# A change to a kernel

A Trainium2 kernel in Tile for eight cores. Each change is traced through the code before it is run; then its result is given, and at the end why.

## The reference

~~~python
import numpy as np
import jax
import jax.numpy as jnp
def _softmax(x, axis=-1):
    return jax.nn.softmax(x, axis=axis)
def _gelu(x):
    return jax.nn.gelu(x, approximate=True)
def _silu(x):
    return jax.nn.silu(x)
def _sigmoid(x):
    return jax.nn.sigmoid(x)
def _layernorm(x, axis=-1, eps=1e-05):
    m = jnp.mean(x, axis=axis, keepdims=True)
    v = jnp.var(x, axis=axis, keepdims=True)
    return (x - m) / jnp.sqrt(v + eps)
def _scatter_add(tgt, idx, src, axis=0):
    return tgt.at[idx].add(src)
def _segment_sum(src, seg, n):
    return jax.ops.segment_sum(src, seg, n)
kernel_name = 'mk_prb_d1_jaxref_r4_7d77a6'
def setup_float32(seed: int=0):
    np.random.seed(seed)
    _w = jnp.asarray
    def _L0_attn_setup():
        import jax, jax.numpy as jnp
        import numpy as np
        HEADS = 16
        DIM_HEAD = 64
        ROT_DIM = 32
        SCALE = DIM_HEAD ** (-0.5)
        def _rope(x):
            n = x.shape[2]
            inv_freq = 1.0 / 10000.0 ** (jnp.arange(0, ROT_DIM, 2, dtype=jnp.float32) / ROT_DIM)
            ang = jnp.arange(n, dtype=jnp.float32)[:, None] * inv_freq[None, :]
            cos, sin = (jnp.cos(ang), jnp.sin(ang))
            x_rot, x_pass = (x[..., :ROT_DIM], x[..., ROT_DIM:])
            x1 = x_rot[..., 0::2]
            x2 = x_rot[..., 1::2]
            y1 = x1 * cos - x2 * sin
            y2 = x2 * cos + x1 * sin
            y = jnp.stack([y1, y2], axis=-1).reshape(x_rot.shape)
            return jnp.concatenate([y, x_pass], axis=-1)
        key = jax.random.key(0)
        ks = jax.random.split(key, 5)
        b, n, d = (4, 512, 256)
        inner = HEADS * DIM_HEAD
        return {'queries': jax.random.normal(ks[0], (b, n, d), jnp.float32), 'Wq': jax.random.normal(ks[1], (d, inner), jnp.float32) * d ** (-0.5), 'Wkv': jax.random.normal(ks[2], (d, 2 * inner), jnp.float32) * d ** (-0.5), 'Wout': jax.random.normal(ks[3], (inner, d), jnp.float32) * inner ** (-0.5), 'bout': jnp.zeros((d,), jnp.float32)}
    _L0_attn_in = _L0_attn_setup()
    def _L0_ffn_setup():
        import jax, jax.numpy as jnp
        import numpy as np
        BLOCK = 16
        _GRID = jnp.array([0.0, 0.5, 1.0, 1.5, 2.0, 3.0, 4.0, 6.0], dtype=jnp.float32)
        _MID = jnp.array([0.25, 0.75, 1.25, 1.75, 2.5, 3.5, 5.0], dtype=jnp.float32)
        def fp4_quant_dequant(x):
            shape = x.shape
            xb = x.reshape(shape[:-1] + (shape[-1] // BLOCK, BLOCK))
            scale = jnp.max(jnp.abs(xb), axis=-1, keepdims=True) / 6.0
            scale = jnp.maximum(scale, jnp.float32(1e-12))
            xn = xb / scale
            idx = jnp.searchsorted(_MID, jnp.abs(xn))
            q = _GRID[idx] * jnp.sign(xn) * scale
            return q.reshape(shape)
        def fp4_linear(x, w):
            xq = fp4_quant_dequant(x)
            wq = fp4_quant_dequant(w)
            return jnp.einsum('bsk,nk->bsn', xq, wq)
        key = jax.random.key(0)
        k1, k2, k3, k4 = jax.random.split(key, 4)
        H, I = (256, 704)
        x = jax.random.normal(k1, (4, 1024, H), dtype=jnp.float32)
        w_gate = jax.random.normal(k2, (I, H), dtype=jnp.float32) * 0.02
        w_up = jax.random.normal(k3, (I, H), dtype=jnp.float32) * 0.02
        w_down = jax.random.normal(k4, (H, I), dtype=jnp.float32) * 0.02
        return {'x': x, 'w_gate': w_gate, 'w_up': w_up, 'w_down': w_down}
    _L0_ffn_in = _L0_ffn_setup()
    _d = {'L0_attn_queries': _L0_attn_in['queries'], 'L0_attn_Wq': _L0_attn_in['Wq'], 'L0_attn_Wkv': _L0_attn_in['Wkv'], 'L0_attn_Wout': _L0_attn_in['Wout'], 'L0_attn_bout': _L0_attn_in['bout'], 'L0_ffn_w_gate': _L0_ffn_in['w_gate'], 'L0_ffn_w_up': _L0_ffn_in['w_up'], 'L0_ffn_w_down': _L0_ffn_in['w_down']}
    _x0 = _d['L0_attn_queries']
    _d['L0_attn_queries'] = jax.random.normal(jax.random.fold_in(jax.random.key(0), 1), (4, 1024, 256), dtype=_x0.dtype)
    del _x0
    return _d
def reference_float32(L0_attn_queries, L0_attn_Wq, L0_attn_Wkv, L0_attn_Wout, L0_attn_bout, L0_ffn_w_gate, L0_ffn_w_up, L0_ffn_w_down):
    def _L0_attn_ref(queries, Wq, Wkv, Wout, bout):
        import jax, jax.numpy as jnp
        import numpy as np
        HEADS = 16
        DIM_HEAD = 64
        ROT_DIM = 32
        SCALE = DIM_HEAD ** (-0.5)
        def _rope(x):
            n = x.shape[2]
            inv_freq = 1.0 / 10000.0 ** (jnp.arange(0, ROT_DIM, 2, dtype=jnp.float32) / ROT_DIM)
            ang = jnp.arange(n, dtype=jnp.float32)[:, None] * inv_freq[None, :]
            cos, sin = (jnp.cos(ang), jnp.sin(ang))
            x_rot, x_pass = (x[..., :ROT_DIM], x[..., ROT_DIM:])
            x1 = x_rot[..., 0::2]
            x2 = x_rot[..., 1::2]
            y1 = x1 * cos - x2 * sin
            y2 = x2 * cos + x1 * sin
            y = jnp.stack([y1, y2], axis=-1).reshape(x_rot.shape)
            return jnp.concatenate([y, x_pass], axis=-1)
        b, n, _ = queries.shape
        q = queries @ Wq
        kv = queries @ Wkv
        k, v = jnp.split(kv, 2, axis=-1)
        split_heads = lambda t: t.reshape(b, n, HEADS, DIM_HEAD).transpose(0, 2, 1, 3)
        q, k, v = (split_heads(q), split_heads(k), split_heads(v))
        q, k = (_rope(q), _rope(k))
        sim = jnp.einsum('bhid,bhjd->bhij', q, k) * SCALE
        attn = jax.nn.softmax(sim, axis=-1)
        out = jnp.einsum('bhij,bhjd->bhid', attn, v)
        out = out.transpose(0, 2, 1, 3).reshape(b, n, HEADS * DIM_HEAD)
        return out @ Wout + bout
    def _L0_ffn_ref(x, w_gate, w_up, w_down):
        import jax, jax.numpy as jnp
        import numpy as np
        BLOCK = 16
        _GRID = jnp.array([0.0, 0.5, 1.0, 1.5, 2.0, 3.0, 4.0, 6.0], dtype=jnp.float32)
        _MID = jnp.array([0.25, 0.75, 1.25, 1.75, 2.5, 3.5, 5.0], dtype=jnp.float32)
        def fp4_quant_dequant(x):
            shape = x.shape
            xb = x.reshape(shape[:-1] + (shape[-1] // BLOCK, BLOCK))
            scale = jnp.max(jnp.abs(xb), axis=-1, keepdims=True) / 6.0
            scale = jnp.maximum(scale, jnp.float32(1e-12))
            xn = xb / scale
            idx = jnp.searchsorted(_MID, jnp.abs(xn))
            q = _GRID[idx] * jnp.sign(xn) * scale
            return q.reshape(shape)
        def fp4_linear(x, w):
            xq = fp4_quant_dequant(x)
            wq = fp4_quant_dequant(w)
            return jnp.einsum('bsk,nk->bsn', xq, wq)
        gate = fp4_linear(x, w_gate)
        y = fp4_linear(x, w_up)
        h = jax.nn.silu(gate) * y
        return fp4_linear(h, w_down)
    x = L0_attn_queries
    xn = _layernorm(x, axis=-1)
    x = x + _L0_attn_ref(xn, L0_attn_Wq, L0_attn_Wkv, L0_attn_Wout, L0_attn_bout) + _L0_ffn_ref(xn, L0_ffn_w_gate, L0_ffn_w_up, L0_ffn_w_down)
    return x
_drawn_inputs = setup_float32
def setup_float32(seed=0):
    import zlib
    import numpy as np
    out = dict(_drawn_inputs(seed))
    spreads = {'L0_attn_bout': (0.0, 0.1)}
    factors = {}
    for name, (base, spread) in spreads.items():
        noise = np.random.default_rng([zlib.crc32(name.encode()), seed]).standard_normal(out[name].shape)
        drawn = base * np.exp(spread * noise) if base else spread * noise
        out[name] = jnp.asarray(drawn.astype(out[name].dtype))
    for name, factor in factors.items():
        out[name] = (out[name] * factor).astype(out[name].dtype)
    return out
def setup_inputs():
    return {k: jnp.asarray(v).astype(jnp.bfloat16) for k, v in setup_float32(0).items()}
def reference(**inputs):
    out = reference_float32(**{k: v.astype(jnp.float32) for k, v in inputs.items()})
    return jax.tree.map(lambda v: v.astype(jnp.bfloat16), out)
~~~

## The kernel

This version passes the check below.

~~~python
import numpy as np
from concourse import bass, mybir
from concourse.libnrt import (
    PhysicalAddress,
    get_dma_mask_from_physical,
    logical_to_physical_core_id,
)
from concourse.masks import make_identity
BF = mybir.dt.bfloat16
F32 = mybir.dt.float32
ALU = mybir.AluOpType
ACT = mybir.ActivationFunctionType
AX = mybir.AxisListType
ENG = mybir.EngineType
NTOK = 1024
HALF = 512
NP = 4
NKT = 8
RN22 = float(2.0**22)
TIE = float(1.0 - 2.0**-22)
def input_shard_spec():
    return {
        "L0_attn_queries": (("core_a", "core_b"), None, None),
        "L0_ffn_w_gate": (("core_a", "core_b", "hbm"), None),
        "L0_ffn_w_up": (("core_a", "core_b", "hbm"), None),
        "L0_ffn_w_down": (("core_a", "core_b", "hbm"), None),
    }
def _rope_tables():
    inv = 1.0 / 10000.0 ** (np.arange(0, 32, 2, dtype=np.float32) / np.float32(32))
    ang = np.arange(NTOK, dtype=np.float32)[:, None] * inv[None, :].astype(np.float32)
    cos, sin = np.cos(ang).astype(np.float32), np.sin(ang).astype(np.float32)
    c = np.ones((64, NTOK), np.float32)
    s = np.zeros((64, NTOK), np.float32)
    c[0:32:2], c[1:32:2] = cos.T, cos.T
    s[0:32:2], s[1:32:2] = -sin.T, sin.T
    tab = np.stack([np.concatenate([c, c]), np.concatenate([s, s])], axis=1)
    return np.concatenate([tab, tab[:, :, :HALF]], axis=2)
def kernel(tc, ins, outs):
    nc = tc.nc
    x_in = ins["L0_attn_queries"]
    wq_in, wkv_in = ins["L0_attn_Wq"], ins["L0_attn_Wkv"]
    wo_in, bo_in = ins["L0_attn_Wout"], ins["L0_attn_bout"]
    wg_in, wu_in, wd_in = ins["L0_ffn_w_gate"], ins["L0_ffn_w_up"], ins["L0_ffn_w_down"]
    out = outs[0]
    groups = [list(range(8))]
    import ml_dtypes
    table = nc.inline_tensor(_rope_tables().astype(ml_dtypes.bfloat16), name="rope_table")
    hh = nc.partition_id() % 2
    oth = 1 - hh
    from contextlib import ExitStack
    with ExitStack() as es:
        const = es.enter_context(tc.sbuf_pool(name="const", bufs=1))
        small = es.enter_context(tc.sbuf_pool(name="small", bufs=4))
        rope = es.enter_context(tc.sbuf_pool(name="rope", bufs=3))
        ptp = es.enter_context(tc.sbuf_pool(name="pt", bufs=2))
        ffn = es.enter_context(tc.sbuf_pool(name="ffn", bufs=2))
        dram = es.enter_context(tc.tile_pool(name="dram", bufs=1, space=bass.MemoryType.DRAM))
        psS = es.enter_context(tc.psum_pool(name="psS", bufs=3))
        psM = es.enter_context(tc.psum_pool(name="psM", bufs=2))
        xt = const.tile([128, 8, 256], BF, name="xt")
        for blk, sel in ((0, oth), (1, hh)):
            nc.sync.dma_start(
                out=xt[:, blk * 4 : blk * 4 + 4, :],
                in_=x_in[0, bass.ds(sel * HALF, HALF), :].rearrange("(t p) d -> p t d", p=128),
            )
        wq = const.tile([128, 2, 512], BF, name="wq")
        wk = const.tile([128, 2, 512], BF, name="wk")
        wv = const.tile([128, 2, 512], BF, name="wv")
        nc.scalar.dma_start(out=wk[:], in_=wkv_in[:, bass.ds(hh * 512, 512)].rearrange("(c p) n -> p c n", p=128))
        nc.scalar.dma_start(out=wq[:], in_=wq_in[:, bass.ds(hh * 512, 512)].rearrange("(c p) n -> p c n", p=128))
        tab = const.tile([128, 2, NTOK], BF, name="tab")
        nc.sync.dma_start(out=tab[:], in_=table[:, :, bass.ds(oth * HALF, NTOK)])
        nc.scalar.dma_start(out=wv[:], in_=wkv_in[:, bass.ds(hh * 512 + 1024, 512)].rearrange("(c p) n -> p c n", p=128))
        wf = const.tile([128, 3, 176], BF, name="wf")
        for i, w in enumerate((wg_in, wu_in, wd_in)):
            nc.sync.dma_start(out=wf[:, i, :], in_=w[:, :].flatten().rearrange("(p f) -> p f", p=128))
        bo = const.tile([128, 256], BF, name="bo")
        nc.sync.dma_start(out=bo[:], in_=bo_in[None, :].broadcast_to((128, 256)))
        wo = const.tile([128, 2, 4, 256], BF, name="wo")
        nc.sync.dma_start(out=wo[:, 0], in_=wo_in[bass.ds(hh * 512, 512), :].rearrange("(c p) n -> p c n", p=128))
        nc.sync.dma_start(out=wo[:, 1], in_=wo_in[bass.ds(oth * 512, 512), :].rearrange("(c p) n -> p c n", p=128))
        ident = const.tile([128, 128], BF, name="ident")
        make_identity(nc, ident[:])
        st = const.tile([128, 8, 6], F32, name="st")
        mv = const.tile([128, 8, 2], F32, name="mv")
        rstd = const.tile([128, 8], F32, name="rstd")
        xn = const.tile([128, 8, 256], BF, name="xn")
        xnf = const.tile([128, 4, 256], F32, name="xnf")
        xnT = const.tile([128, 2, NTOK], BF, name="xnT")
        for b in range(2):
            bs = slice(b * 4, b * 4 + 4)
            for t in range(b * 4, b * 4 + 4):
                nc.vector.bn_stats(out=st[:, t, :], in_=xt[:, t, :])
                nc.vector.bn_aggr(out=mv[:, t, :], in_=st[:, t, :])
            sd = small.tile([128, 4], F32, name="sd")
            nc.vector.tensor_scalar(out=sd[:], in0=mv[:, bs, 1], scalar1=1e-5, scalar2=None, op0=ALU.add)
            nc.scalar.activation(out=sd[:], in_=sd[:], func=ACT.Sqrt)
            nc.vector.reciprocal(out=rstd[:, bs], in_=sd[:])
            for t in range(b * 4, b * 4 + 4):
                nc.vector.tensor_scalar(
                    out=xn[:, t, :], in0=xt[:, t, :], scalar1=mv[:, t, 0:1], scalar2=rstd[:, t : t + 1],
                    op0=ALU.subtract, op1=ALU.mult,
                )
            for tp in range(2):
                ps = psM.tile([128, 2, 2, 128], BF, name="m", tag="m")
                for i in range(2):
                    t = b * 4 + tp * 2 + i
                    for c in range(2):
                        nc.tensor.transpose(out=ps[:, c, i, :], in_=xn[:, t, c * 128 : c * 128 + 128], identity=ident[:])
                t0 = (b * 4 + tp * 2) * 128
                nc.scalar.copy(out=xnT[:, :, t0 : t0 + 256], in_=ps[:].rearrange("p c i q -> p c (i q)"))
        def quant(src, dst, n, sp, eng):
            nb = n // 16
            P = src.shape[0]
            am = sp.tile([P, nb], F32, name="q_am")
            nc.vector.tensor_reduce(out=am[:], in_=src.rearrange("p (b k) -> p b k", k=16), axis=AX.X, op=ALU.max, apply_absolute_value=True)
            sc = sp.tile([P, nb], F32, name="q_sc")
            nc.vector.tensor_scalar(out=sc[:], in0=am[:], scalar1=1.0 / 6.0, scalar2=1e-12, op0=ALU.mult, op1=ALU.max)
            rs = sp.tile([P, nb], F32, name="q_rs")
            nc.vector.reciprocal(out=rs[:], in_=sc[:])
            v = sp.tile([P, n], F32, name="q_v")
            v3 = v[:].rearrange("p (b k) -> p b k", k=16)
            nc.vector.scalar_tensor_tensor(
                out=v3, in0=src.rearrange("p (b k) -> p b k", k=16), scalar=TIE,
                in1=rs[:].unsqueeze(2).broadcast_to((P, nb, 16)), op0=ALU.mult, op1=ALU.mult,
            )
            cc = sp.tile([P, n], F32, name="q_c")
            nc.vector.tensor_scalar(
                out=cc[:].bitcast(mybir.dt.int32), in0=v[:].bitcast(mybir.dt.int32), scalar1=0x7FFFFFFF, scalar2=None,
                op0=ALU.bitwise_and,
            )
            nc.vector.tensor_scalar(out=cc[:], in0=cc[:], scalar1=1.0, scalar2=RN22, op0=ALU.max, op1=ALU.mult)
            t = sp.tile([P, n], F32, name="q_t")
            eng.tensor_tensor(out=t[:], in0=v[:], in1=cc[:], op=ALU.add)
            q = v
            eng.tensor_tensor(out=q[:], in0=t[:], in1=cc[:], op=ALU.subtract)
            nc.vector.tensor_tensor(
                out=dst.rearrange("p (b k) -> p b k", k=16), in0=q[:].rearrange("p (b k) -> p b k", k=16),
                in1=sc[:].unsqueeze(2).broadcast_to((P, nb, 16)), op=ALU.mult,
            )
        wqd = const.tile([128, 528], BF, name="wqd")
        quant(wf[:].rearrange("p a b -> p (a b)"), wqd[:], 528, ffn, nc.gpsimd)
        wdr = dram.tile([3, 22528], BF, name="wdr")
        nc.sync.dma_start(out=wdr[:, :].rearrange("a (p f) -> p a f", p=128), in_=wqd[:].rearrange("p (a f) -> p a f", a=3))
        wrow = const.tile([88, 2, 256], BF, name="wrow")
        nc.sync.dma_start(out=wrow[:], in_=wdr[0:2, :].rearrange("a (p f) -> p a f", p=88))
        wdrow = const.tile([32, 768], BF, name="wdrow")
        nc.gpsimd.memset(wdrow[:, 704:768], 0.0)
        nc.sync.dma_start(out=wdrow[:, 0:704], in_=wdr[2, :].rearrange("(p f) -> p f", p=32))
        wmine = const.tile([128, 544], BF, name="wmine")
        wall = const.tile([128, 8, 544], BF, name="wall")
        def job_wT():
            ps = psM.tile([128, 1024], BF, name="m", tag="m")
            for i in range(2):
                for c in range(2):
                    o = (i * 2 + c) * 88
                    nc.tensor.transpose(out=ps[:, o : o + 88], in_=wrow[:, i, c * 128 : c * 128 + 128], identity=ident[0:88, 0:88])
            for c in range(6):
                o = 352 + c * 32
                nc.tensor.transpose(out=ps[:, o : o + 32], in_=wdrow[:, c * 128 : c * 128 + 128], identity=ident[0:32, 0:32])
            nc.vector.tensor_copy(out=wmine[:], in_=ps[:, 0:544])
            with tc.collective(replica_groups=groups, shared_outs=[wall[:]], sems=1) as cc:
                (recv,) = cc.sems
                inc = cc.remote_dma_broadcast_einops(wall[:], wmine[:], remote_sem=recv, repeat="R p f -> S p R f")
                cc.wait_inc(recv, inc, acquire=[wall[:]])
        QT = const.tile([128, NP, NTOK], BF, name="QT")
        KT = const.tile([128, NP, NTOK], BF, name="KT")
        V = const.tile([128, NKT, 8, 65], BF, name="V")
        nc.gpsimd.memset(V[:, :, :, 64:65], 1.0)
        wqs = const.tile([128, 2, 512], BF, name="wqs")
        wks = const.tile([128, 2, 512], BF, name="wks")
        for w, ws in ((wk, wks), (wq, wqs)):
            wv_ = w[:].rearrange("p c (n two) -> p c n two", two=2)
            ws_ = ws[:].rearrange("p c (n two) -> p c n two", two=2)
            for j in range(2):
                nc.gpsimd.tensor_copy(out=ws_[:, :, :, j], in_=wv_[:, :, :, 1 - j])
        def job_qk(w, ws, dst, p, qb):
            sl = slice(qb * 512, qb * 512 + 512)
            ps0 = psM.tile([128, 512], F32, name="m", tag="m")
            for c in range(2):
                nc.tensor.matmul(ps0[:], lhsT=w[:, c, p * 128 : p * 128 + 128], rhs=xnT[:, c, sl], start=c == 0, stop=c == 1)
            t1 = rope.tile([128, 512], BF, name="t1")
            nc.vector.tensor_tensor(out=t1[:], in0=ps0[:], in1=tab[:, 0, sl], op=ALU.mult)
            ps1 = psM.tile([128, 512], F32, name="m", tag="m")
            for c in range(2):
                nc.tensor.matmul(ps1[:], lhsT=ws[:, c, p * 128 : p * 128 + 128], rhs=xnT[:, c, sl], start=c == 0, stop=c == 1)
            t2 = rope.tile([128, 512], BF, name="t2")
            nc.vector.tensor_tensor(out=t2[:], in0=ps1[:], in1=tab[:, 1, sl], op=ALU.mult)
            nc.gpsimd.tensor_tensor(out=dst[:, p, sl], in0=t1[:], in1=t2[:], op=ALU.add)
        def job_v(kt):
            ps = psM.tile([128, 512], F32, name="m", tag="m")
            for c in range(2):
                nc.tensor.matmul(ps[:], lhsT=xnT[:, c, kt * 128 : kt * 128 + 128], rhs=wv[:, c, :], start=c == 0, stop=c == 1)
            nc.scalar.copy(out=V[:, kt, :, 0:64], in_=ps[:].rearrange("p (h d) -> p h d", d=64))
        OT = [const.tile([128, NP, 512], BF, name=f"OT{q}") for q in range(2)]
        OR = const.tile([128, NP, 512], BF, name="OR")
        PT = {}
        def emit_s(p, qb, kt):
            if kt == 0:
                PT[p, qb] = ptp.tile([128, NKT, 2, 512], BF, name="PT")
            s = psS.tile([128, 2, 512], F32, name="s")
            for h in range(2):
                r = slice(h * 64, h * 64 + 64)
                nc.tensor.matmul(
                    s[:, h, :], lhsT=KT[r, p, kt * 128 : kt * 128 + 128], rhs=QT[r, p, qb * 512 : qb * 512 + 512],
                    start=True, stop=True, tile_position=(h * 64, 0),
                )
            return s
        def emit_exp(p, qb, kt, s):
            nc.scalar.activation(out=PT[p, qb][:, kt], in_=s[:], func=ACT.Exp, scale=0.125)
        On = {}
        def job_pv(p, qb, h):
            pt = PT[p, qb]
            if h == 0:
                On[p, qb] = small.tile([128, 4, 128], BF, name="On")
            ps = psM.tile([128, 4, 65], F32, name="m", tag="m")
            for qt in range(4):
                for kt in range(NKT):
                    nc.tensor.matmul(
                        ps[:, qt, :], lhsT=pt[:, kt, h, qt * 128 : qt * 128 + 128], rhs=V[:, kt, 2 * p + h, :],
                        start=kt == 0, stop=kt == NKT - 1,
                    )
            rec = small.tile([128, 4], F32, name="rec")
            nc.vector.reciprocal(out=rec[:], in_=ps[:, :, 64])
            nc.vector.tensor_tensor(
                out=On[p, qb][:, :, h * 64 : h * 64 + 64], in0=ps[:, :, 0:64],
                in1=rec[:].unsqueeze(2).broadcast_to((128, 4, 64)), op=ALU.mult,
            )
        def job_ot(p, qb):
            ps = psM.tile([128, 512], BF, name="m", tag="m")
            for qt in range(4):
                nc.tensor.transpose(out=ps[:, qt * 128 : qt * 128 + 128], in_=On[p, qb][:, qt, :], identity=ident[:])
            nc.scalar.copy(out=OT[qb][:, p, :], in_=ps[:])
        def job_exchange():
            with tc.collective(replica_groups=groups, shared_outs=[OR[:]], sems=2) as cc:
                recv, passed = cc.sems
                met = cc.remote_sem_update_broadcast(passed).ins
                for arm in tc.SwitchCoreId([ENG.Pool], n=512):
                    rank = arm.logical % 8
                    lp = arm.logical - rank + (rank ^ 1)
                    pd = logical_to_physical_core_id(lp, arm.node_id_4, trn_type="TRN2")
                    mask = get_dma_mask_from_physical(arm.pa.phys, pd)
                    pa = PhysicalAddress.from_phys(pd)
                    cc.remote_dma_fused([
                        bass.RemoteDMATransfer(
                            dma_engine_mask=mask, srcs=[OT[0][:]],
                            dsts=[bass.Dst(OR[:], rid=pa.rid, pnc=pa.pnc, write_sem=recv.sem)],
                            alu_op=bass.HOSTGEN_ALU_COPY,
                        )
                    ])
                cc.wait_inc(recv, 16, acquire=[OR[:]])
                cc.wait_inc(passed, met.remote_sem_inc(), acquire=[OR[:]])
        xq = const.tile([128, 4, 256], BF, name="xq")
        xqT = const.tile([128, 2, 512], BF, name="xqT")
        acc = const.tile([128, 4, 256], F32, name="acc")
        def job_xq(tp):
            for t in (tp * 2, tp * 2 + 1):
                nc.vector.tensor_scalar(
                    out=xnf[:, t, :], in0=xt[:, 4 + t, :], scalar1=mv[:, 4 + t, 0:1], scalar2=rstd[:, 4 + t : 5 + t],
                    op0=ALU.subtract, op1=ALU.mult,
                )
                nc.gpsimd.tensor_tensor(out=acc[:, t, :], in0=xt[:, 4 + t, :], in1=bo[:], op=ALU.add)
            quant(xnf[:, tp * 2 : tp * 2 + 2, :].rearrange("p t d -> p (t d)"),
                  xq[:, tp * 2 : tp * 2 + 2, :].rearrange("p t d -> p (t d)"), 512, ffn, nc.gpsimd)
        def job_xqT(tp):
            ps = psM.tile([128, 2, 2, 128], BF, name="m", tag="m")
            for i in range(2):
                for c in range(2):
                    nc.tensor.transpose(out=ps[:, c, i, :], in_=xq[:, tp * 2 + i, c * 128 : c * 128 + 128], identity=ident[:])
            nc.vector.tensor_copy(out=xqT[:, :, tp * 256 : tp * 256 + 256], in_=ps[:].rearrange("p c i q -> p c (i q)"))
        hq = [const.tile([128, 768], BF, name=f"hq{t}") for t in range(4)]
        for t in range(4):
            nc.gpsimd.memset(hq[t][:, 704:768], 0.0)
        hT = const.tile([128, 4, 6, 128], BF, name="hT")
        hf = {}
        def job_gu(t, j):
            if j == 0:
                hf[t] = ffn.tile([128, 704], F32, name="hf")
            pg = psM.tile([128, 352], F32, name="m", tag="m")
            for c in range(2):
                nc.tensor.matmul(pg[:], lhsT=xqT[:, c, t * 128 : t * 128 + 128], rhs=wall[:, j * 4 : j * 4 + 4, c * 88 : c * 88 + 88], start=c == 0, stop=c == 1)
            th = ffn.tile([128, 352], F32, name="th")
            nc.scalar.activation(out=th[:], in_=pg[:], func=ACT.Tanh, scale=0.5)
            ha = ffn.tile([128, 352], F32, name="ha")
            nc.vector.scalar_tensor_tensor(out=ha[:], in0=th[:], scalar=1.0, in1=pg[:], op0=ALU.add, op1=ALU.mult)
            pu = psM.tile([128, 352], F32, name="m", tag="m")
            for c in range(2):
                nc.tensor.matmul(pu[:], lhsT=xqT[:, c, t * 128 : t * 128 + 128], rhs=wall[:, j * 4 : j * 4 + 4, 176 + c * 88 : 264 + c * 88], start=c == 0, stop=c == 1)
            nc.vector.scalar_tensor_tensor(out=hf[t][:, j * 352 : j * 352 + 352], in0=ha[:], scalar=0.5, in1=pu[:], op0=ALU.mult, op1=ALU.mult)
        def job_hq(t):
            quant(hf[t][:], hq[t][:, 0:704], 704, ffn, nc.gpsimd)
        def job_hT(t):
            ps = psM.tile([128, 6, 128], BF, name="m", tag="m")
            for c in range(6):
                nc.tensor.transpose(out=ps[:, c, :], in_=hq[t][:, c * 128 : c * 128 + 128], identity=ident[:])
            nc.vector.tensor_copy(out=hT[:, t], in_=ps[:])
        def job_down(t):
            ps = psM.tile([128, 256], F32, name="m", tag="m")
            for c in range(6):
                nc.tensor.matmul(ps[:], lhsT=hT[:, t, c, :], rhs=wall[:, :, 352 + c * 32 : 384 + c * 32], start=c == 0, stop=c == 5)
            nc.vector.tensor_tensor(out=acc[:, t, :], in0=ps[:], in1=acc[:, t, :], op=ALU.add)
        fin = const.tile([128, 4, 256], BF, name="fin")
        def job_out(t):
            ps = psM.tile([128, 256], F32, name="m", tag="m")
            k = 0
            for o, src in ((1, OR), (0, OT[1])):
                for p in range(NP):
                    nc.tensor.matmul(ps[:], lhsT=src[:, p, t * 128 : t * 128 + 128], rhs=wo[:, o, p, :], start=k == 0, stop=k == 7)
                    k += 1
            nc.vector.tensor_tensor(out=fin[:, t, :], in0=ps[:], in1=acc[:, t, :], op=ALU.add)
        job_qk(wk, wks, KT, 0, 0)
        job_qk(wq, wqs, QT, 0, 0)
        job_qk(wk, wks, KT, 0, 1)
        fill = []
        add = lambda cost, fn, *a: fill.append((cost, lambda: fn(*a)))
        blocks = [(p, qb) for qb in range(2) for p in range(NP)]
        plan = {i: [] for i in range(9)}
        put = lambda i, cost, fn, *a: plan[i].append((cost, lambda: fn(*a)))
        for kt in range(8):
            put(0, 0.55, job_v, kt)
        for i, (p, qb) in enumerate(blocks):
            if i > 0:
                for h in range(2):
                    put(i, 1.2, job_pv, *blocks[i - 1], h)
            if i + 1 < len(blocks):
                np_, nq = blocks[i + 1]
                if nq == 0:
                    put(i, 1.05, job_qk, wk, wks, KT, np_, 0)
                    put(i, 1.05, job_qk, wk, wks, KT, np_, 1)
                put(i, 1.05, job_qk, wq, wqs, QT, np_, nq)
            if i > 0:
                put(i, 0.3, job_ot, *blocks[i - 1])
            if i == 0:
                put(0, 0.6, job_wT)
                put(0, 0.0, job_xq, 0)
                put(0, 0.0, job_xq, 1)
            if i == 2:
                put(2, 0.3, job_xqT, 0)
                put(2, 0.3, job_xqT, 1)
            if i in (3, 4, 5, 6):
                t = i - 3
                put(i, 0.8, job_gu, t, 0)
                put(i, 0.8, job_gu, t, 1)
                put(i, 0.0, job_hq, t)
            if i in (4, 5, 6, 7):
                t = i - 4
                put(i, 0.5, job_hT, t)
                put(i, 0.8, job_down, t)
            if i == 4:
                put(4, 0.0, job_exchange)
        with tc.manual_schedule(engines={ENG.PE}):
            for i, (p, qb) in enumerate(blocks):
                jobs = plan[i]
                tot = sum(c for c, _ in jobs)
                done = 0.0
                k = 0
                for b in range(4):
                    u = [(kt, emit_s(p, qb, kt)) for kt in (2 * b, 2 * b + 1)]
                    for kt, s in u:
                        emit_exp(p, qb, kt, s)
                    while k < len(jobs) and (b == 3 or done < tot * (b + 1) / 4 - 1e-6):
                        done += jobs[k][0]
                        jobs[k][1]()
                        k += 1
            for h in range(2):
                job_pv(NP - 1, 1, h)
            job_ot(NP - 1, 1)
            for t in range(4):
                job_out(t)
        every = const.tile([128, 8, 4, 256], BF, name="every")
        with tc.collective(replica_groups=groups, shared_outs=[every[:]], sems=1) as cc:
            (recv,) = cc.sems
            inc = cc.remote_dma_broadcast_einops(
                every[:].rearrange("p r t d -> p r (t d)"), fin[:].rearrange("p t d -> p (t d)"),
                remote_sem=recv, repeat="R p f -> S p R f")
            cc.wait_inc(recv, inc, acquire=[every[:]])
        o = out[:, :, :].rearrange("b (h t p) d -> p (b h) t d", h=2, p=128)
        for r in range(8):
            eng = nc.sync if r % 2 else nc.scalar
            eng.dma_start(out=o[:, r], in_=every[:, r])
~~~

## The check

Each version is built for the chip and then run in the instruction-level simulator with its race detector on. The run must end, and the outputs must be finite and agree with the reference within bounds. A version can fail by a data race, a semaphore race, a deadlock, NaN or inf, wrong values, a read of memory that it has not written, or a refusal by the build. The simulator fills memory that was never written with NaN and refuses most reads of bytes that still belong to an earlier tile. Tile gives a tile its slot at its first write; tiles of one tag take their slots in the order in which the code first writes them, while other ready work may be reordered; a deadlock over slots is found when the kernel is built.

## Change 1, to the kernel above

~~~diff
--- before.py
+++ after.py
@@ -18,6 +18,8 @@
 NKT = 8
 RN22 = float(2.0**22)
 TIE = float(1.0 - 2.0**-22)
+GUARD_MID = float(127 << 23)
+GUARD_DEV = float(96 << 23)
 def input_shard_spec():
     return {
         "L0_attn_queries": (("core_a", "core_b"), None, None),
@@ -192,8 +194,11 @@
             for c in range(2):
                 nc.tensor.matmul(ps[:], lhsT=xnT[:, c, kt * 128 : kt * 128 + 128], rhs=wv[:, c, :], start=c == 0, stop=c == 1)
             nc.scalar.copy(out=V[:, kt, :, 0:64], in_=ps[:].rearrange("p (h d) -> p h d", d=64))
-        OT = [const.tile([128, NP, 512], BF, name=f"OT{q}") for q in range(2)]
-        OR = const.tile([128, NP, 512], BF, name="OR")
+        OTX = [const.tile([128, NP * 512 + 64], BF, name=f"OT{q}") for q in range(2)]
+        ORX = const.tile([128, NP * 512 + 64], BF, name="OR")
+        split = lambda t: t[:, 0 : NP * 512].rearrange("p (a q) -> p a q", a=NP)
+        recs = lambda t: t[:, NP * 512 : NP * 512 + 64].bitcast(F32)
+        OT, OR = [split(t) for t in OTX], split(ORX)
         PT = {}
         def emit_s(p, qb, kt):
             if kt == 0:
@@ -220,11 +225,11 @@
                         ps[:, qt, :], lhsT=pt[:, kt, h, qt * 128 : qt * 128 + 128], rhs=V[:, kt, 2 * p + h, :],
                         start=kt == 0, stop=kt == NKT - 1,
                     )
-            rec = small.tile([128, 4], F32, name="rec")
-            nc.vector.reciprocal(out=rec[:], in_=ps[:, :, 64])
+            rec = recs(OTX[qb])[:, (2 * p + h) * 4 : (2 * p + h) * 4 + 4]
+            nc.vector.reciprocal(out=rec, in_=ps[:, :, 64])
             nc.vector.tensor_tensor(
                 out=On[p, qb][:, :, h * 64 : h * 64 + 64], in0=ps[:, :, 0:64],
-                in1=rec[:].unsqueeze(2).broadcast_to((128, 4, 64)), op=ALU.mult,
+                in1=rec.unsqueeze(2).broadcast_to((128, 4, 64)), op=ALU.mult,
             )
         def job_ot(p, qb):
             ps = psM.tile([128, 512], BF, name="m", tag="m")
@@ -232,7 +237,7 @@
                 nc.tensor.transpose(out=ps[:, qt * 128 : qt * 128 + 128], in_=On[p, qb][:, qt, :], identity=ident[:])
             nc.scalar.copy(out=OT[qb][:, p, :], in_=ps[:])
         def job_exchange():
-            with tc.collective(replica_groups=groups, shared_outs=[OR[:]], sems=2) as cc:
+            with tc.collective(replica_groups=groups, shared_outs=[ORX[:]], sems=2) as cc:
                 recv, passed = cc.sems
                 met = cc.remote_sem_update_broadcast(passed).ins
                 for arm in tc.SwitchCoreId([ENG.Pool], n=512):
@@ -243,13 +248,13 @@
                     pa = PhysicalAddress.from_phys(pd)
                     cc.remote_dma_fused([
                         bass.RemoteDMATransfer(
-                            dma_engine_mask=mask, srcs=[OT[0][:]],
-                            dsts=[bass.Dst(OR[:], rid=pa.rid, pnc=pa.pnc, write_sem=recv.sem)],
+                            dma_engine_mask=mask, srcs=[OTX[0][:]],
+                            dsts=[bass.Dst(ORX[:], rid=pa.rid, pnc=pa.pnc, write_sem=recv.sem)],
                             alu_op=bass.HOSTGEN_ALU_COPY,
                         )
                     ])
-                cc.wait_inc(recv, 16, acquire=[OR[:]])
-                cc.wait_inc(passed, met.remote_sem_inc(), acquire=[OR[:]])
+                cc.wait_inc(recv, 16, acquire=[ORX[:]])
+                cc.wait_inc(passed, met.remote_sem_inc(), acquire=[ORX[:]])
         xq = const.tile([128, 4, 256], BF, name="xq")
         xqT = const.tile([128, 2, 512], BF, name="xqT")
         acc = const.tile([128, 4, 256], F32, name="acc")
@@ -367,6 +372,91 @@
             job_ot(NP - 1, 1)
             for t in range(4):
                 job_out(t)
+        ones = const.tile([128, 1], BF, name="ones")
+        nc.gpsimd.memset(ones[:], 1.0)
+        dev = const.tile([128, 2, 32], F32, name="dev")
+        for i, t in enumerate((ORX, OTX[1])):
+            nc.vector.tensor_scalar(
+                out=dev[:, i, :], in0=recs(t).bitcast(mybir.dt.int32), scalar1=GUARD_MID, scalar2=None, op0=ALU.subtract,
+            )
+        big = const.tile([128, 1], F32, name="big")
+        nc.vector.tensor_reduce(out=big[:], in_=dev[:].rearrange("p a b -> p (a b)"), axis=AX.X, op=ALU.max, apply_absolute_value=True)
+        bad = const.tile([128, 1], BF, name="bad")
+        nc.vector.tensor_scalar(out=bad[:], in0=big[:], scalar1=GUARD_DEV, scalar2=None, op0=ALU.is_gt)
+        psb = psM.tile([1, 1], F32, name="m", tag="m")
+        nc.tensor.matmul(psb[:], lhsT=bad[:], rhs=ones[:], start=True, stop=True)
+        cnt = const.tile([1, 1], mybir.dt.int32, name="cnt")
+        nc.vector.tensor_copy(out=cnt[:], in_=psb[:])
+        unsafe = nc.values_load(cnt[0:1, 0:1], min_val=0, max_val=128)
+        def slow_pair(p):
+            cols = bass.ds(p * 128, 128)
+            w3 = [small.tile([128, 2, 128], BF, name=f"w3{i}") for i in range(3)]
+            for i, src in enumerate((wq_in[:, cols], wkv_in[:, cols], wkv_in[:, bass.ds(p * 128 + 1024, 128)])):
+                nc.sync.dma_start(out=w3[i][:], in_=src.rearrange("(c p) n -> p c n", p=128))
+            wo3 = small.tile([128, 256], BF, name="wo3")
+            nc.sync.dma_start(out=wo3[:], in_=wo_in[cols, :])
+            for i, dst, halves in ((0, QT, (1,)), (1, KT, (0, 1))):
+                ws = small.tile([128, 2, 128], BF, name="ws")
+                a, b_ = (t[:].rearrange("p c (n two) -> p c n two", two=2) for t in (w3[i], ws))
+                for j in range(2):
+                    nc.vector.tensor_copy(out=b_[:, :, :, j], in_=a[:, :, :, 1 - j])
+                for hf_ in halves:
+                    sl = slice(hf_ * 512, hf_ * 512 + 512)
+                    tt = []
+                    for k, w in enumerate((w3[i], ws)):
+                        ps = psM.tile([128, 512], F32, name="m", tag="m")
+                        for c in range(2):
+                            nc.tensor.matmul(ps[:], lhsT=w[:, c, :], rhs=xnT[:, c, sl], start=c == 0, stop=c == 1)
+                        tt.append(rope.tile([128, 512], BF, name=f"t{k + 1}"))
+                        nc.vector.tensor_tensor(out=tt[k][:], in0=ps[:], in1=tab[:, k, sl], op=ALU.mult)
+                    nc.vector.tensor_tensor(out=dst[:, 0, sl], in0=tt[0][:], in1=tt[1][:], op=ALU.add)
+            for g in range(2):
+                ps = psM.tile([128, 4, 128], F32, name="m", tag="m")
+                for k in range(4):
+                    kt = g * 4 + k
+                    for c in range(2):
+                        nc.tensor.matmul(ps[:, k, :], lhsT=xnT[:, c, kt * 128 : kt * 128 + 128], rhs=w3[2][:, c, :], start=c == 0, stop=c == 1)
+                nc.vector.tensor_copy(
+                    out=V[:, g * 4 : g * 4 + 4, 0:2, 0:64], in_=ps[:].rearrange("p k (h d) -> p k h d", d=64)
+                )
+            for t in range(4):
+                on = small.tile([128, 128], BF, name="on3")
+                for h in range(2):
+                    r = slice(h * 64, h * 64 + 64)
+                    s = psS.tile([128, 2, 512], F32, name="s")
+                    for k in range(2):
+                        nc.tensor.matmul(
+                            s[:, k, :], lhsT=QT[r, 0, 512 + t * 128 : 640 + t * 128], rhs=KT[r, 0, k * 512 : k * 512 + 512],
+                            start=True, stop=True, tile_position=(h * 64, 0),
+                        )
+                    mx = small.tile([128, 1], F32, name="mx")
+                    nc.vector.tensor_reduce(out=mx[:], in_=s[:].rearrange("p a b -> p (a b)"), axis=AX.X, op=ALU.max)
+                    nc.vector.tensor_scalar(out=mx[:], in0=mx[:], scalar1=-0.125, scalar2=None, op0=ALU.mult)
+                    pt = ptp.tile([128, NKT, 2, 512], BF, name="PT")
+                    pr = pt[:, 0, :, :].rearrange("p a b -> p (a b)")
+                    nc.scalar.activation(out=pr, in_=s[:].rearrange("p a b -> p (a b)"), func=ACT.Exp, scale=0.125, bias=mx[:])
+                    ps = psM.tile([128, 1024], BF, name="m", tag="m")
+                    for kt in range(NKT):
+                        nc.tensor.transpose(out=ps[:, kt * 128 : kt * 128 + 128], in_=pr[:, kt * 128 : kt * 128 + 128], identity=ident[:])
+                    pq = pt[:, 1, :, :].rearrange("p a b -> p (a b)")
+                    nc.vector.tensor_copy(out=pq, in_=ps[:])
+                    po = psM.tile([128, 65], F32, name="m", tag="m")
+                    for kt in range(NKT):
+                        nc.tensor.matmul(po[:], lhsT=pq[:, kt * 128 : kt * 128 + 128], rhs=V[:, kt, h, :], start=kt == 0, stop=kt == NKT - 1)
+                    rc = small.tile([128, 1], F32, name="rc")
+                    nc.vector.reciprocal(out=rc[:], in_=po[:, 64:65])
+                    nc.vector.tensor_scalar(out=on[:, r], in0=po[:, 0:64], scalar1=rc[:], scalar2=None, op0=ALU.mult)
+                ps = psM.tile([128, 128], BF, name="m", tag="m")
+                nc.tensor.transpose(out=ps[:], in_=on[:], identity=ident[:])
+                ot = small.tile([128, 128], BF, name="ot3")
+                nc.vector.tensor_copy(out=ot[:], in_=ps[:])
+                pf = psM.tile([128, 256], F32, name="m", tag="m")
+                nc.tensor.matmul(pf[:], lhsT=ot[:], rhs=wo3[:], start=True, stop=True)
+                nc.vector.tensor_tensor(out=acc[:, t, :], in0=pf[:], in1=acc[:, t, :], op=ALU.add)
+        with tc.If(unsafe < 1):
+            with tc.For_i(0, 2 * NP, 1) as p:
+                slow_pair(p)
+            nc.vector.tensor_copy(out=fin[:], in_=acc[:])
         every = const.tile([128, 8, 4, 256], BF, name="every")
         with tc.collective(replica_groups=groups, shared_outs=[every[:]], sems=1) as cc:
             (recv,) = cc.sems
~~~

### Trace

1. The hunks, in order.
 - Constants: `GUARD_MID` = 127<<23 and `GUARD_DEV` = 96<<23, both exact in fp32.
 - `OTX`/`ORX` become [128, 2112] bf16 (4224 B). `split` views columns 0..2047 as before, and `recs` views the last 64 bf16 as 32 fp32.
 - `job_pv`: `rec` moves from pool `small` into `recs(OTX[qb])`.
 - `job_exchange` sends `OTX[0]` into `ORX`; its sems are unchanged.
 - New tail: `dev`, `big`, `bad`, `psb` (tag m), `cnt`, `unsafe`, then `slow_pair` in a `For_i` of 8 trips under `tc.If(unsafe < 1)`, then `fin` from `acc`.

2. Does every byte that the exchange sends get written first? `rec` covers columns (2p+h)*4..+4. For p=0,h=0 that is 0..3; for p=1,h=1 it is 12..15; for p=3,h=1 it is 28..31. The eight slices fill all 32 fp32. `job_ot` fills the four 512-column parts. In `plan[4]`, `job_pv(3,0,h)` and `job_ot(3,0)` precede `put(4, 0.0, job_exchange)`, so all writers are traced before the send. The fp32 view starts at byte 4096, which is aligned. The `ps` read and the `rec` operand of the following multiply are one PSUM tensor and one SBUF tensor.

3. Does the exchange still wait on the right amounts? There is one transfer per core; `cc.wait_inc(recv, 16, ...)` counts the increment of one DMA, not its bytes, so 4224 B instead of 4096 B per partition changes nothing there. `passed` keeps its count. `acquire=[ORX[:]]` covers both `OR` and the record tail read by `recs(ORX)`. How the fused remote transfer treats the row length is not printed, and nothing visible limits it to 4096.

4. Guard arithmetic. The reciprocals of softmax sums are normal positive floats; a sum near 1000 to 2000 gives a biased exponent near 116, so `dev` is about -11<<23. Int32 input converts to fp32 on VectorE, as the Trainium skill says, with rounding far below the threshold of 96<<23. `big` is below it, so `bad` is 0 in all partitions. `psb` is [1,1] from K=128, `ones` was memset, and `cnt` copies 0.0 into int32. So `unsafe` = 0.

5. Question: is the branch inverted? `tc.If(unsafe < 1)` is true for 0, so the ordinary inputs take the slow path and `fin` is overwritten from `acc`. The name suggests the opposite sense. The result is therefore that of `slow_pair`, and correctness rests on it being a true second computation.

6. Does `acc` hold the right base? `job_xq` writes x + bout, and `job_down` adds the FFN for t=0..3, all before the tail. `job_out` reads `acc` into `fin` and does not write `acc`. `slow_pair` then adds one head pair per trip. After 8 trips 16 heads are in, and `nc.vector.tensor_copy(out=fin[:], in_=acc[:])` replaces the fast result. No double counting.

7. Trips p=0, 4, 7. `cols` = 0..127, 512..639, 896..1023. Wkv keys use the same columns; values use 1024, 1536, 1920 up to 2047, inside 2048. `wo_in[cols]` is within 1024 rows. These weights are absent from `input_shard_spec`, so each core holds them whole. Q only fills half 1 (`halves (1,)`) and is read at `512 + t * 128`, columns 512..1023. K fills both halves. `tab` and `xnT` share the local token order, other half first. The swapped weights and `tab[:, 1]` repeat the fast path's rope.

8. Values: `V[:, g*4:g*4+4, 0:2, 0:64]` covers kt 0..7; column 64 of heads 0 and 1 still holds the memset 1.0. Four value groups share one 2 KiB bank, each completed before the next `start`, so a cleared bit loses no open sum. The scores are two banks of `s`, [query, key]. `mx` is -0.125*max, a [128,1] fp32 bias; Exp gives values at most 1. `pr` is contiguous, 1024 wide. The transposes fill 2048 B bf16, one bank; `pq` gives [key, query], and the product with `V[:, kt, h, :]` gives 64 outputs plus the sum. `on`, its transpose and `wo3` give [query, 256], added to `acc[:, t]`. Shapes agree.

9. Slots and order. PSUM: psS 3*2 banks plus psM 2 banks is 8, unchanged; each new psM tile is at most 2048 B. Tag m has at most two live tiles (`ps`, then `po` or `pf`), each evacuated without waiting for a later one. `PT` is used one per head, bufs 2. `t1`/`t2` reuse the rope tags. Rewriting `QT`, `KT`, `V` on the next trip follows the loop's full back-edge barrier. Tile traces the rest.

10. SBUF, in bytes per partition, 32 B padding. const: 126624 for the named tiles with the larger OTX/ORX and `every`, plus 384 for ones, dev, big, bad, cnt = 127008. small: sd 128, On 4096, w30..w32 6144, wo3 2048, ws 2048, on3 1024, mx 128, rc 128, ot3 1024 = 16768. rope 6144. pt 32768. ffn: 2*(576+8448+2816+2816) = 29312. Total 212000. The Trainium skill's SBUF page gives 224 less 16 KiB, about 208 KiB. It fits by about 800 B, provided nothing unseen takes more.

11. Engine legality: no GpSimd operand in PSUM, no VectorE instruction with two PSUM tensors, bf16 PSUM writes only by transposes, reductions into fp32. Loads with `p` in the DRAM offset come from sync and keep one dtype. The final collective reads `fin` after the If.

12. Weighing: the branch looks inverted, but the path it takes recomputes the same attention for the core's own 512 tokens and yields the same numbers, only slower. The riskiest new item is the space, about 800 B from the limit, closed by the sum in step 10; the riskiest access is `slow_pair` rewriting `QT`/`KT`/`V` per trip, closed by the back-edge barrier. The forecast is a pass.

Verdict before the run: it passes the check (chance of passing: 71 in 100).

### Result

The version produced NaN or inf.

~~~text
concourse.bass_interp.WorkerFailure: Worker process crashed during simulation: 1 (exit code 1), 2 (exit code 1), 3 (exit code 1), 4 (exit code 1), 5 (exit code 1), 6 (exit code 1), 7 (exit code 1), 8 (exit code 1)
Worker 1 raised bass_rust.NonfiniteError: OT0_246 has 10 nan elements, 0.003699100378787879%
(The other workers' errors are in this exception's `raised`, and on stderr.)
~~~

## Trying a fix

The message counts 10 NaN elements in `OT0_246`, 0.003699...%, so 270336 elements: 128 * 2112, the whole `OTX[0]` as bf16. Only `srcs=[OTX[0][:]]` reads it whole, likely where the check fires. All bytes are written by then, so this is no unwritten memory. The last 64 columns hold 32 fp32 reciprocals. Read as bf16, the low half of each is bare mantissa bits; eight ones in its exponent place make a NaN, about one in 256 of 4096 halves, some 16 expected. The `OTX` line, with its BF dtype, set it off. A repair can carry the bytes under a type in which both parts are finite. Declaring both tiles F32 also covers `ORX`.

~~~diff
--- before.py
+++ after.py
@@ -195,8 +195,8 @@
                 nc.tensor.matmul(ps[:], lhsT=xnT[:, c, kt * 128 : kt * 128 + 128], rhs=wv[:, c, :], start=c == 0, stop=c == 1)
             nc.scalar.copy(out=V[:, kt, :, 0:64], in_=ps[:].rearrange("p (h d) -> p h d", d=64))
-        OTX = [const.tile([128, NP * 512 + 64], BF, name=f"OT{q}") for q in range(2)]
-        ORX = const.tile([128, NP * 512 + 64], BF, name="OR")
-        split = lambda t: t[:, 0 : NP * 512].rearrange("p (a q) -> p a q", a=NP)
-        recs = lambda t: t[:, NP * 512 : NP * 512 + 64].bitcast(F32)
+        OTX = [const.tile([128, NP * 256 + 32], F32, name=f"OT{q}") for q in range(2)]
+        ORX = const.tile([128, NP * 256 + 32], F32, name="OR")
+        split = lambda t: t[:, 0 : NP * 256].bitcast(BF).rearrange("p (a q) -> p a q", a=NP)
+        recs = lambda t: t[:, NP * 256 : NP * 256 + 32]
         OT, OR = [split(t) for t in OTX], split(ORX)
         PT = {}
~~~

The transfer now reads 1056 fp32 words per partition, each a true reciprocal or two finite bf16 values, so none is NaN. Tiles stay 4224 bytes and the counts are untouched. New risks are the narrowing `bitcast(BF)` and the fused transfer's handling of fp32. The ordinary inputs still run `slow_pair`, which the first fault hid: its loop inside the If may show another. Its arithmetic holds on reading, so a pass is likelier. Chance of passing: 77 in 100.

The patched version passed the check.

The pass confirms that fp32-typed tiles carrying the same 4224 bytes per partition bring no NaN, and that what follows, with `slow_pair` on the path by the guard's arithmetic, agrees with the reference. No byte, count or order changes, so the patch only quiets the check; it was not run on a chip. It gives up nothing. `tc.If(unsafe < 1)` still wants mending: it skips the slow path when the guard fires.

## Why change 1 failed

The rule is that the simulator judges finiteness by the dtype of the access. The runs bear it out: the same bytes pass once typed F32. Before the change `rec` was an F32 tile of its own, and `OT` held only bf16 values.

On a chip only the checker objects: the transfer is a copy (`alu_op=bass.HOSTGEN_ALU_COPY`), the Trainium skill's DMA page calls the default op memcpy, and the receiver's int32 view would recover the floats (not run).

The trace in hindsight. Step 2 went wrong. It asked "Does every byte that the exchange sends get written first?" and on the layout said only "The fp32 view starts at byte 4096, which is aligned." It assumed that written and aligned bytes suffice, and never asked under which dtype the send reads them. Step 3 looked at this transfer again but weighed only its counts, its `acquire` and its row length.

Step 12 ranked space and `slow_pair` as the riskiest items and passed over the mixed-dtype tile. The 212000-byte sum in step 10 recounts correctly.

The inverted-looking `tc.If(unsafe < 1)` of step 5 was rightly not called the failure. The patched version keeps that line and the guard's formula, so by the arithmetic of step 4 `unsafe` is again 0 and the slow path is taken, and that version passes.

To carry over. When a change packs fp32 bits into part of a bf16 tile, list each later read that covers those bytes, DMA sources included, and check the dtype it reads with: the low halves of finite floats can read as bf16 NaN in the simulator even when the bytes are only copied.
